# A change to a kernel

A Trainium2 kernel in raw Bass. Each change is traced through the code before it is run; then its result is given, and at the end why.

## The inputs

The reference program's inputs, by name, type and shape:

~~~text
x: float32 [4096, 512]
adj: int32 [4096, 4096]
L0_gnn_Wq: float32 [512, 512]
L0_gnn_bq: float32 [512]
L0_gnn_Wk: float32 [512, 512]
L0_gnn_bk: float32 [512]
L0_gnn_Wv: float32 [512, 512]
L0_gnn_bv: float32 [512]
L0_gnn_Wo: float32 [512, 512]
L0_gnn_bo: float32 [512]
L0_gnn_W1: float32 [2048, 512]
L0_gnn_b1: float32 [2048]
L0_gnn_W2: float32 [512, 2048]
L0_gnn_b2: float32 [512]
L0_gnn_ln1_g: float32 [512]
L0_gnn_ln1_b: float32 [512]
L0_gnn_ln2_g: float32 [512]
L0_gnn_ln2_b: float32 [512]
~~~

## The kernel

This version passes the check below. Parts that the changes do not touch are left out, as marked.

~~~python
import numpy as np
import concourse.bass as bass
from concourse import mybir
from contextlib import ExitStack
F32 = mybir.dt.float32
F32R = mybir.dt.float32r
BF16 = mybir.dt.bfloat16
F16 = mybir.dt.float16
I32 = mybir.dt.int32
U32 = mybir.dt.uint32
ALU = mybir.AluOpType
ACT = mybir.ActivationFunctionType
AX = mybir.AxisListType
P = 128
N = 4096
D = 512
H = 8
DK = D // H
# ... lines 19 to 21 left out
CD = D // P
CF = F // P
QT = 64
T = N // QT
HP = H // 2
VW = 2 * DK + 1
KVW = D + HP * VW
G = 512
NG = N // G
TG = G // P
TQ = G // QT
RF = 256
NF = N // RF
TF = RF // P
CK = 2
KEYS = CK * P
MASKED = -8e9
RESET = 1e30
# ... lines 40 to 42 left out
NB = 6
ROUNDS = (T * (N // KEYS) + NB - 1) // NB
IMAX = (ROUNDS + 2) * NB
# ... lines 46 to 50 left out
SPAN = ITEMS * KEYS
W = SPAN // P
WIDE = W + CELL
BLOCKS = (ROUNDS * NB + NB + ITEMS - 1) // ITEMS
FILL = -(-(BLOCKS * SPAN + WIDE) // (2 * P)) * 2
DUMP = FILL * P
REC_K, REC_ADJ, REC_REL, REC = 0, CK, 2 * CK, 3 * CK
def wait_alone(engine, passed, *waits):
# ... lines 59 to 65 stand in the diff
        ps = lambda name, shape: ctx.enter_context(nc.psum_tensor(f"qkv_{name}", shape, F32))
        with ExitStack() as loaded:
            raw = lambda name, cols: loaded.enter_context(nc.sbuf_tensor(f"qkv_{name}", [P, CD, cols], F32))
            w = [raw(f"w_{n}", D) for n in "qkv"]
            x = [raw(f"x_{b}", G) for b in range(2)]
        w_low = [sb(f"w_low_{n}", [P, CD, D], F32R) for n in "qkv"]
        x_low = [sb(f"x_low_{b}", [P, CD, G], F32R) for b in range(2)]
# ... lines 73 to 79 stand in the diff
        kv = [sb(f"kv_{b}", [P, TG, KVW]) for b in range(2)]
        ADJ = 4
        adj = sb("adj", [P, ADJ, B, QT], I32)
        own = sb("own", [P, T])
        below = sb("below", [P, P])
        ident = sb("ident", [P, P])
        dump = sb("dump", [P, T])
        weight = sb("weight", [P, B])
        cell = sb("cell", [P, T])
        iota_item = sb("iota_item", [P, IMAX])
        ones = sb("ones", [P, P])
        red = sb("red", [P, 2, TQ, B])
        found = sb("found", [P, TQ, B])
        heavy = sb("heavy", [P, TQ, B])
        word = sb("word", [P, T, 2])
        cnt = sb("cnt", [P, T])
        gi = sb("gi", [P, T], I32)
        gf = sb("gf", [P, T])
        cum = sb("cum", [P, T])
        place = sb("place", [P, TQ])
        filled = sb("filled", [P, TQ])
        index = sb("index", [P, T], I32)
        diag = sb("diag", [T, T])
        end = sb("end", [T, 1])
        past = sb("past", [T, IMAX])
        rnd = sb("rnd", [P, IMAX // NB])
# ... lines 106 to 109 left out
        part = lambda n, cols: room[:, n * WIDE:n * WIDE + cols]
        cells = room[:, 0:2 * WIDE].rearrange("p (w k) -> p w k", k=2)
        low = [part(2 + n, WIDE) for n in range(2)]
        top = [part(4 + n, WIDE) for n in range(2)]
        since = [part(6 + n, WIDE) for n in range(2)]
        z = [part(8 + n, W) for n in range(8)]
        rec = room[:, 16 * WIDE:16 * WIDE + REC * W // CK].bitcast(I32).rearrange("p (w r) -> p w r", r=REC)
        it_f = it_tile[:, :].bitcast(F32)
# ... lines 118 to 124 stand in the diff
        zeroed = sem("zeroed")
        zeros_out = sem("zeros_out")
        q_sum, q_done = sem("q_sum"), sem("q_done")
        kv_sum, kv_done = sem("kv_sum"), sem("kv_done")
        bias_done = sem("bias_done")
# ... lines 130 to 132 left out
        adj_in = [sem(f"adj_in_{b}") for b in range(ADJ)]
        red_done = sem("red_done")
        cnt_done = sem("cnt_done")
        base_done = sem("base_done")
        placed = sem("placed")
# ... lines 138 to 143 stand in the diff
        passed = sem("passed")
        block = ctx.enter_context(nc.Block())
# ... lines 146 to 158 stand in the diff
                sp.dma_start(adj[:, t % ADJ, :, :], a["adj_tab"][t * N:(t + 1) * N, :].rearrange("(p b) q -> p b q", b=B))\
                    .then_inc(adj_in[t % ADJ], 16)
                if t == ADJ - 1:
                    sp.wait_ge(zeroed, 1)
                    for n in range(4):
                        sp.dma_start(cell_tab[n * (DUMP // 4):(n + 1) * (DUMP // 4), :].rearrange("(p f) a -> p (f a)", p=P),
                                     q[0][:, :, :, :].rearrange("p t c q -> p (t c q)")[:, 0:FILL // 2]).then_inc(zeros_out, 16)
            sp.wait_ge(counted, 1)
            sp.wait_ge(scattered, 16 * T)
            count = sp.value_load(blocks[0:1, 0:1], min_val=1, max_val=BLOCKS)
            with sp.Fori(0, count) as k:
                wait_alone(sp, passed, (cells_free, k + 1))
                sp.dma_start(cells[:, 0:W, :], cell_tab[bass.ds(k * SPAN, SPAN), :].rearrange("(p f) a -> p f a", p=P))\
                    .then_inc(cells_in, 16)
                sp.dma_start(cells[:, W:WIDE, :],
                             cell_tab[bass.ds(k * SPAN + W, SPAN), :].rearrange("(p f) a -> p f a", p=P)[:, 0:CELL, :])\
                    .then_inc(cells_in, 16)
                wait_alone(sp, passed, (rec_done, k + 1))
                sp.dma_start(rec_tab[bass.ds(k * (SPAN // CK), SPAN // CK), :].rearrange("(p f) r -> p (f r)", p=P),
                             rec[:, :, :].rearrange("p f r -> p (f r)")).then_inc(rec_out, 16)
            for b in range(2):
                sp.wait_ge(q_out[b], 16 * NG // 2)
# ... lines 181 to 186 stand in the diff
                    at = D + c * VW + DK
                    pool.memset(kv[b][:, :, at:at + 1], 1.0).then_inc(zeroed, 1)
            pool.wait_ge(zeros_out, 16 * 4)
            def scatter(n):
                wait_alone(pool, passed, (placed, n + 1))
                for t in range(n * TQ, (n + 1) * TQ):
                    pool.indirect_dma_start(out=cell_tab, out_offset=bass.IndirectOffsetOnAxis(ap=index[:, t:t + 1].bitcast(U32), axis=0),
                                            in_=word[:, t, :], in_offset=None).then_inc(scattered, 16)
            def load(g):
                wait_alone(pool, passed, (kv_sum, (g - 1) * 2 * TG))
                pool.dma_start(x[g % 2][:, :, :], a["xT"][:, g * G:(g + 1) * G].rearrange("(c p) n -> p c n", p=P))\
                    .then_inc(x_in[g % 2], 16)
            def split(g):
                b = g % 2
                wait_alone(pool, passed, (x_high_done, g + 1))
                pool.tensor_tensor(x_low[b][:, :, :], x[b][:, :, :], x_high[b][:, :, :].bitcast(F32), ALU.subtract)\
                    .then_inc(x_low_done, 1)
            for g in range(2, NG):
                load(g)
                if g >= 3:
                    scatter(g - 3)
# ... lines 208 to 217 stand in the diff
            TERMS = [(i, l, k) for i in range(CD) for l, k in PASSES]
            def sums(n):
                pe.wait_ge(cnt_done, n + 1)
                tiles = slice(n * TQ, (n + 1) * TQ)
# ... lines 222 to 230 stand in the diff
                for c in range(CD):
                    chunk(g * CHUNKS + c)
                    if g == 0 and c == 0:
                        pe.wait_ge(w_low_done, 1)
                    if g or c >= 2:
                        pe.wait_ge(q_done, g * CD + c - 1)
# ... lines 237 to 240 left out
                for t in range(TG):
                    for n in range(2):
                        at = 2 * t + n
# ... lines 244 to 249 stand in the diff
                            mm = pe.matmul(kv_ps[:, at % 4, :], row_part(b, l)[:, i, t * P:(t + 1) * P], weight_part(1 + n, k)[:, i, :],
                                           start=(i, l, k) == TERMS[0], stop=n == 1 and (i, l, k) == TERMS[-1])
                        if n == 0:
                            mm = pe.matmul(kv_ps[:, at % 4, :], pick[:, :], bk_parts[:, :], start=False, stop=True)
# ... lines 254 to 264 stand in the diff
                act.dma_start(x[g % 2][:, :, :], a["xT"][:, g * G:(g + 1) * G].rearrange("(c p) n -> p c n", p=P))\
                    .then_inc(x_first[g], 16)
            load(0)
            load(1)
            for dst, name in zip((own, below, ident, dump, weight, cell, iota_item), CONSTS):
                act.dma_start(dst[:, :], a[name]).then_inc(c_in, 16)
            def split(g):
                if g < 2:
                    act.wait_ge(x_first[g], 16)
                else:
# ... lines 275 to 289 stand in the diff
                    act.wait_ge(q_out[b], g // 2 * 16)
                for c in range(CD):
                    act.wait_ge(q_sum, g * CD + c + 1)
                    act.activation(q[b][:, :, c, :], q_ps[:, c % 2, :].rearrange("p (t q) -> p t q", q=QT),
                                   ACT.Identity, bias=bq[:, c:c + 1]).then_inc(q_done, 1)
                act.wait_ge(q_done, (g + 1) * CD)
                act.dma_start(q_tab[g * TQ * P:(g + 1) * TQ * P, :].rearrange("(t p) f -> p t f", p=P),
                              q[b][:, :, :, :].rearrange("p t c q -> p t (c q)")).then_inc(q_out[b], 16)
                if g and g + 1 < NG:
                    split(g + 1)
                if g >= 2:
# ... lines 301 to 306 stand in the diff
                    pairs = kv[b][:, t, D:KVW].rearrange("p (c v) -> p c v", v=VW)
                    heads = kv_ps[:, (at + 1) % 4, :].rearrange("p (c j d) -> p c j d", j=2, d=DK)
                    act.activation(pairs[:, :, 0:DK], heads[:, :, 0, :], ACT.Copy)
                    act.activation(pairs[:, :, DK + 1:VW], heads[:, :, 1, :], ACT.Copy).then_inc(kv_done, 1)
                act.wait_ge(kv_done, (g + 1) * 2 * TG)
# ... lines 312 to 317 stand in the diff
            def link(ins):
                nonlocal at
                at = at + 1
                ins.then_inc(chain, 1)
                dve.wait_ge(chain, at)
            link(dve.memset(ones[:, :], 1.0))
            link(dve.memset(pick[:, :].bitcast(F32), 0.0))
# ... lines 325 to 332 stand in the diff
                   .then_inc(x_low_done, 1)
            split(0)
            for n in range(3):
# ... lines 336 to 343 stand in the diff
                   .then_inc(red_done, 1)
            def marks(n):
                tiles = slice(n * TQ, (n + 1) * TQ)
                dve.wait_ge(red_done, (n + 1) * TQ)
                link(dve.scalar_tensor_tensor(found[:, :, :], red[:, n % 2, :, :], 0.0, own[:, tiles].unsqueeze(2).broadcast_to([P, TQ, B]),
                                              op0=ALU.not_equal, op1=ALU.max))
                link(dve.tensor_reduce(cnt[:, tiles], found[:, :, :], AX.X, ALU.add))
                dve.sem_inc(cnt_done, 1)
                link(dve.tensor_tensor(heavy[:, :, :], found[:, :, :], weight[:, :].unsqueeze(1).broadcast_to([P, TQ, B]), ALU.mult))
# ... lines 353 to 355 left out
            def starts(n):
                tiles = slice(n * TQ, (n + 1) * TQ)
                lower, total = (l_ps[:, 0, n * 2 * TQ + k * TQ:n * 2 * TQ + (k + 1) * TQ] for k in range(2))
                dve.wait_ge(base_done, n + 1)
                link(dve.tensor_scalar(gi[:, tiles], total, float(KEYS - 1), None, op0=ALU.add))
                link(dve.tensor_scalar(gi[:, tiles], gi[:, tiles], KEYS.bit_length() - 1, None, op0=ALU.arith_shift_right))
                link(dve.tensor_copy(gf[:, tiles], gi[:, tiles]))
                link(dve.tensor_tensor_scan(cum[:, tiles], ones[:, 0:TQ], gf[:, tiles], cum[:, n * TQ - 1:n * TQ] if n else 0.0,
                                            op0=ALU.mult, op1=ALU.add))
                link(dve.tensor_tensor(gf[:, tiles], cum[:, tiles], gf[:, tiles], ALU.subtract))
                link(dve.scalar_tensor_tensor(place[:, :], gf[:, tiles], float(KEYS), lower, op0=ALU.mult, op1=ALU.add))
                link(dve.tensor_scalar(filled[:, :], cnt[:, tiles], 0.0, None, op0=ALU.is_gt))
                link(dve.scalar_tensor_tensor(place[:, :], place[:, :], float(CELL), dump[:, tiles], op0=ALU.add, op1=ALU.subtract))
# ... lines 369 to 377 stand in the diff
            starts(NG - 1)
            link(dve.tensor_tensor(diag[:, :], cum[0:T, :], ident[0:T, 0:T], ALU.mult))
            link(dve.tensor_reduce(end[:, :], diag[:, :], AX.X, ALU.add))
            link(dve.tensor_scalar(past[:, :], iota_item[0:T, :], end[:, 0:1], None, op0=ALU.is_ge))
            dve.sem_inc(past_done, 1)
            last = cum[:, T - 1:T]
            link(dve.tensor_scalar(rnd[:, :], iota_item[:, 0:IMAX:NB], last, None, op0=ALU.is_lt))
            link(dve.tensor_reduce(need[:, 0:1], rnd[:, :], AX.X, ALU.add))
            link(dve.tensor_copy(rounds[:, 0:1], need[:, 0:1]))
            link(dve.tensor_scalar(rounds[:, 1:2], need[:, 0:1], -1.0, None, op0=ALU.add))
            link(dve.tensor_scalar(need[:, 1:2], need[:, 0:1], float(NB), float(NB), op0=ALU.mult, op1=ALU.add))
            link(dve.tensor_scalar(blk[:, :], iota_item[:, 0:IMAX:ITEMS], need[:, 1:2], None, op0=ALU.is_lt))
            link(dve.tensor_reduce(need[:, 1:2], blk[:, :], AX.X, ALU.add))
# ... lines 391 to 405 stand in the diff
                nonlocal at
                at = k * LINKS + links_from
                links = 0
# ... lines 409 to 415 left out
                do(dve.scalar_tensor_tensor(since[0], cells[:, :, 1], 0.0, iota_item[:, 1:WIDE + 1], op0=ALU.is_gt, op1=ALU.mult))
                lows, tops, begun = cells[:, :, 0], cells[:, :, 1], since[0]
                lo, turn = 0, 0
                for step in (1, 2, 4, 8, 16):
                    here, back = slice(lo + step, WIDE), slice(lo, WIDE - step)
                    new_low, new_top, new_begun = low[turn], top[turn], since[1 - turn]
                    do(dve.scalar_tensor_tensor(new_low[:, here], tops[:, here], 0.0, lows[:, back], op0=ALU.is_equal, op1=ALU.mult))
# ... lines 423 to 426 left out
                    lo, turn = lo + step, 1 - turn
                do(dve.tensor_tensor(z0, iota_item[:, CELL + 1:WIDE + 1], begun[:, CELL:], ALU.subtract))
# ... lines 429 to 431 left out
                do(dve.scalar_tensor_tensor(i3, i3, -1.0, i1, op0=ALU.mult, op1=ALU.add))
                do(dve.tensor_scalar(i4, i3, 2, 0x333333, op0=ALU.logical_shift_right, op1=ALU.bitwise_and))
                do(dve.tensor_scalar(i3, i3, 0x333333, None, op0=ALU.bitwise_and))
                do(dve.scalar_tensor_tensor(i3, i3, 1.0, i4, op0=ALU.mult, op1=ALU.add))
                do(dve.tensor_scalar(i4, i3, 4, None, op0=ALU.logical_shift_right))
                do(dve.scalar_tensor_tensor(i3, i3, 1.0, i4, op0=ALU.mult, op1=ALU.add))
# ... lines 438 to 440 left out
                do(dve.tensor_tensor(z6, z5, i4, ALU.mult))
# ... lines 442 to 448 left out
                do(dve.scalar_tensor_tensor(i4, i4, 1.0, i3, op0=ALU.mult, op1=ALU.add))
                do(dve.tensor_tensor(z7, z0, i4, ALU.is_ge))
                do(dve.tensor_tensor(z5, z5, z7, ALU.add))
                do(dve.tensor_tensor(z7, z7, i4, ALU.mult))
                do(dve.tensor_tensor(z6, z6, z7, ALU.max))
                do(dve.tensor_tensor(z0, z0, z6, ALU.subtract))
                do(dve.tensor_scalar(i3, i2, SUB * (CELL // SUB - 1), None, op0=ALU.logical_shift_left))
                do(dve.tensor_tensor(i1, i1, i3, ALU.bitwise_or))
                do(dve.tensor_scalar(i3, z5, float(SUB), None, op0=ALU.mult))
# ... lines 458 to 460 left out
                for n in range(SUB - 1):
                    do(dve.tensor_scalar(i3, z6.bitcast(I32), 23, 23, op0=ALU.logical_shift_right, op1=ALU.logical_shift_left))
                    do(dve.scalar_tensor_tensor(z4, z0, n + 0.5, z3, op0=ALU.is_gt, op1=ALU.mult))
                    do(dve.tensor_tensor(z6, z6, z4, ALU.subtract))
                do(dve.tensor_scalar(i3, z6.bitcast(I32), 23, None, op0=ALU.logical_shift_right))
                do(dve.tensor_scalar(z4, z6, 0.0, None, op0=ALU.is_gt))
                do(dve.scalar_tensor_tensor(z5, z5, float(SUB), i3, op0=ALU.mult, op1=ALU.add))
                do(dve.tensor_scalar(i3, i2, SUB, P - 1, op0=ALU.logical_shift_right, op1=ALU.bitwise_and))
                do(dve.scalar_tensor_tensor(z5, i3, float(CELL), z5, op0=ALU.mult, op1=ALU.add))
                do(dve.scalar_tensor_tensor(z1, z5, -126.0, z4, op0=ALU.add, op1=ALU.mult))
                do(dve.tensor_scalar(i3, i2, SUB + P.bit_length() - 1, None, op0=ALU.logical_shift_right))
                do(dve.tensor_copy(z2, i3))
                part = lambda c: rec[:, :, c:c + CK]
                pairs = lambda ap: ap.rearrange("p (f c) -> p f c", c=CK)
                do(dve.tensor_scalar(part(REC_K), pairs(z1), -1.0, None, op0=ALU.add))
                do(dve.scalar_tensor_tensor(z3, z2, -float(QT), z1, op0=ALU.mult, op1=ALU.add))
                do(dve.scalar_tensor_tensor(z3, z3, float(QT), z4, op0=ALU.add, op1=ALU.mult))
                do(dve.tensor_scalar(part(REC_REL).bitcast(F32), pairs(z3), -1.0, None, op0=ALU.add))
                do(dve.scalar_tensor_tensor(z2, z2, float(N), z1, op0=ALU.mult, op1=ALU.add))
                do(dve.scalar_tensor_tensor(z2, z2, float(-1 - (T + 1) * N), z4, op0=ALU.add, op1=ALU.mult))
                do(dve.tensor_scalar(part(REC_ADJ), pairs(z2), float(T * N), None, op0=ALU.add))
                assert links == LINKS, links
                dve.sem_inc(rec_done, 1)
                dve.wait_ge(rec_out, k * 16 + 16)
# ... lines 485 to 503 stand in the diff
        maskT = ring("maskT", R2, [P, CK, 2, QT], BF16)
        kT = ring("kT", R2, [P, HP, KEYS])
        s = ring("s", R2, [P, HP, KEYS])
        pT = sb("pT", [P, U, HB * CK, P])
        gmax = ring("gmax", NB, [P, HP])
        mrun = ring("mrun", NB, [P, HP])
        mdiff = ring("mdiff", NB, [P, HP])
        negm = ring("negm", NB, [P, HP])
        alpha = ring("alpha", NB, [P, HP])
        orun = ring("orun", R3, [P, HP, DK + 1])
        tr_ps = ps("tr_ps", [P, BANK])
        s_ps = ps("s_ps", [P, R2, U, BANK])
# ... lines 516 to 522 stand in the diff
        maskT_done = sem("maskT_done")
        tr_done, tr_read = sem("tr_done"), sem("tr_read")
        s_done = sem("s_done")
        max_done = sem("max_done")
        stat_done = sem("stat_done")
        alpha_done = sem("alpha_done")
        p_done = sem("p_done")
        pT_done, pT_read = sem("pT_done"), sem("pT_read")
# ... lines 531 to 537 stand in the diff
        class Item:
            def __init__(self, k, b):
                self.k, self.b = k + b // NB, b % NB
                self.i = self.k * NB + self.b
                self.uses = self.k * 16 + 16
            def ahead(self, n):
                return Item(self.k, self.b + n)
            def reused(self, n):
                return not (isinstance(self.i, int) and self.i < n)
# ... lines 547 to 551 left out
            with engine.Fori(1, count) as k:
                for b in range(NB):
                    step(Item(k, b))
# ... lines 555 to 562 stand in the diff
                return tab[bass.ds(first, P), :]
            def load_rec(it):
                if it.reused(NB):
                    wait_alone(sp, passed,
                               (maskT_done, it.i - NB + 1),
                               (kv_in[it.b], it.k * (16 * CK)))
                sp.dma_start(rec[it.b][:, :], rec_tab[bass.ds(it.i * P, P), :]).then_inc(rec_in[it.b], 16)
            def load_q(it):
                if it.reused(R3):
                    wait_alone(sp, passed, (s_done, it.i - R3 + 1))
                sp.dma_start(qT[it.b % R3][:, :, :].rearrange("p c q -> p (c q)"), rows(q_tab, it)).then_inc(q_in[it.b % R3], 16)
            def store(it):
                if it.reused(1):
                    wait_alone(sp, passed, (ctx_stored, it.i * 16))
                wait_alone(sp, passed, (o_done, it.i + 1))
                sp.dma_start(rows(ctx_out, it), orun[it.b % R3][:, :, :].rearrange("p h d -> p (h d)")).then_inc(ctx_stored, 16)
            def step(it):
                load_q(it.ahead(Q_AHEAD))
# ... lines 581 to 591 stand in the diff
                load_rec(Item(0, b))
            each_step(sp, step, count)
# ... lines 594 to 600 stand in the diff
                wait_alone(sp, passed, (q_in[b], count * (NB // R3 * 16) + (16 * len(range(b, Q_AHEAD, R3)))))
        @block.gpsimd
        def _(pool):
            count = pool.value_load(rounds[0:1, 0:1], min_val=2, max_val=ROUNDS)
            def gather(out, src, index, **bounds):
                return pool.indirect_dma_start(out=out, out_offset=None, in_=src,
                                               in_offset=bass.IndirectOffsetOnAxis(ap=index.bitcast(U32), axis=0), **bounds)
            def load_adj(it):
                wait_alone(pool, passed, (rec_in[it.b], it.uses))
                if it.reused(R3):
                    wait_alone(pool, passed, (maskT_done, it.i - R3 + 1))
                for c in range(CK):
# ... lines 613 to 620 stand in the diff
                    gather(kv[it.b][:, c, :], kv_tab, rec[it.b][:, REC_K + c:REC_K + c + 1],
                           bounds_check=N - 1, oob_is_err=False).then_inc(kv_in[it.b], 16)
            def step(it):
                load_adj(it.ahead(ADJ_AHEAD))
                load_kv(it.ahead(KV_AHEAD))
# ... lines 626 to 629 left out
            for b in range(R3):
                wait_alone(pool, passed, (adj_in[b], count * (NB // R3 * 16 * CK) + 16 * CK * len(range(b, ADJ_AHEAD, R3))))
            for b in range(NB):
                wait_alone(pool, passed, (kv_in[b], count * (16 * CK) + 16 * CK * len(range(b, KV_AHEAD, NB))))
        @block.tensor
        def _(pe):
            pe.wait_ge(const_in, 32)
            pe.wait_ge(init, 3)
            count = pe.value_load(rounds[0:1, 0:1], min_val=2, max_val=ROUNDS)
            def keysT(it, u):
                if u == 0:
                    pe.wait_ge(kv_in[it.b], it.uses * CK)
                if u or it.reused(1):
                    pe.wait_ge(tr_read, it.i * U + u)
                for n in range(HB * CK):
                    at, c = (u * HB + n // CK) * P, n % CK
                    mm = pe.transpose(tr_ps[:, n * P:(n + 1) * P], kv[it.b][:, c, at:at + P], ident[:, :])
                mm.then_inc(tr_done, 1)
            def scores(it):
# ... lines 649 to 652 left out
                if it.reused(R2):
                    pe.wait_ge(p_done, (it.i - R2 + 1) * U)
                for c in range(CK):
# ... lines 656 to 701 left out
        def _(act):
            act.wait_ge(const_in, 32)
            count = act.value_load(rounds[0:1, 0:1], min_val=2, max_val=ROUNDS)
            def keysT(it, u):
                act.wait_ge(tr_done, it.i * U + u + 1)
                if u == 0 and it.reused(R2):
                    act.wait_ge(s_done, it.i - R2 + 1)
                act.activation(kT[it.b % R2][:, u * HB:(u + 1) * HB, :].rearrange("p c k -> p (c k)"), tr_ps[:, :], ACT.Copy)\
                   .then_inc(tr_read, 1)
            def probs(it):
                act.wait_ge(stat_done, it.i + 1)
                if it.reused(NB):
                    act.wait_ge(o_done, it.i - NB + 1)
                act.activation(alpha[it.b][:, :], mdiff[it.b][:, :], ACT.Exp, scale=SCALE).then_inc(alpha_done, 1)
                if it.reused(R2):
# ... lines 717 to 723 left out
            def probT(it, j):
                act.wait_ge(pT_done, it.i * U + j + 1)
                if it.reused(1):
                    act.wait_ge(pv_done, (it.i - 1) * U + j + 1)
                act.activation(pT[:, j, :, :].rearrange("p c q -> p (c q)"), pT_ps[:, j, :], ACT.Copy).then_inc(pT_read, 1)
            def step(it):
                keysT(it.ahead(3), 0)
                probT(it, 0)
                probT(it, 1)
                keysT(it.ahead(3), 1)
                probs(it.ahead(1))
            for b in range(3):
                for u in range(U):
                    keysT(Item(0, b), u)
            probs(Item(0, 0))
# ... lines 739 to 746 stand in the diff
            dve.wait_ge(const_in, 32)
            dve.tensor_copy(ident_b[:, :], ident[:, :]).then_inc(init, 1)
            count = dve.value_load(rounds[0:1, 0:1], min_val=2, max_val=ROUNDS)
            STAT, MASK, FADE = 3, CK, 1
            PER = STAT + MASK + FADE
            AHEAD = 3 * MASK + 2 * STAT
            def link(ins, at):
                ins.then_inc(chain, 1)
                dve.wait_ge(chain, at)
            def masks(it, at):
                dve.wait_ge(rec_in[it.b], it.uses)
                dve.wait_ge(adj_in[it.b % R3], it.use(R3) * (16 * CK))
                if it.reused(1):
                    dve.wait_ge(maskT_done, it.i)
                for c in range(CK):
                    dve.scalar_tensor_tensor(sums[:, c, :], iota[:, :], rec[it.b][:, REC_REL + c:REC_REL + c + 1].bitcast(F32),
                                             adj[it.b % R3][:, c, :], op0=ALU.is_equal, op1=ALU.add).then_inc(chain, 1)
                dve.wait_ge(chain, at + CK)
                if it.reused(R2):
                    dve.wait_ge(s_done, it.i - R2 + 1)
                dve.tensor_scalar(maskT[it.b % R2][:, :, :, :], sums[:, :, :].unsqueeze(2).broadcast_to([P, CK, 2, QT]), 0.0, MASKED,
                                  op0=ALU.is_equal, op1=ALU.mult).then_inc(maskT_done, 1)
            def stats(it, at):
                old, new = mrun[(it.b - 1) % NB][:, :], mrun[it.b][:, :]
                reset = it_reset[:, bass.ds(it.i, 1)]
                wait_alone(dve, passed, (s_done, it.i + 1))
                if it.reused(NB):
# ... lines 774 to 778 left out
                dve.scalar_tensor_tensor(mdiff[it.b][:, :], old, reset, new, op0=ALU.add, op1=ALU.subtract).then_inc(chain, 1)
                link(dve.tensor_scalar(negm[it.b][:, :], new, -SCALE, None, op0=ALU.mult), at + 3)
                dve.sem_inc(stat_done, 1)
# ... lines 782 to 804 left out
def feed_forward(nc, x_rows, ctx_rows, weights, rest, vec, raw, xr, b_v, b_1, ident_in, out):
    with ExitStack() as ctx:
        sb = lambda name, shape, dt=F32: ctx.enter_context(nc.sbuf_tensor(f"ff_{name}", shape, dt))
        sem = lambda name: ctx.enter_context(nc.semaphore(f"ff_{name}"))
        ps = lambda name, shape: ctx.enter_context(nc.psum_tensor(f"ff_{name}", shape, F32))
        ident = sb("ident", [P, P])
# ... lines 811 to 827 left out
        zero = sb("zero", [P, 1])
# ... lines 829 to 832 left out
        c_in, cx_in, x_in, stored = sem("c_in"), sem("cx_in"), sem("x_in"), sem("stored")
# ... lines 834 to 848 left out
        passed = sem("passed")
        block = ctx.enter_context(nc.Block())
        first = lambda g: isinstance(g, int) and g == 0
        FB = BANK // RF
        HB1 = CF // FB
        TB = CD // FB
        SLICE = CD * D
# ... lines 856 to 869 left out
        def _(sp):
            rows = lambda ap, g: ap[bass.ds(g * RF, RF), :].rearrange("(t p) f -> p t f", p=P)
            def load_cx(g):
                if not first(g):
                    wait_alone(sp, passed, (cn_done, g))
                tiles = ctx_rows[bass.ds(g * (2 * RF), 2 * RF), :].rearrange("(t n j q) f -> n q t j f", n=2, j=2, q=QT)
                for n in range(2):
                    for t in range(TF):
                        sp.dma_start(cx[n * QT:(n + 1) * QT, t, :, :, :].rearrange("q j c v -> q j (c v)"), tiles[n, :, t, :, :]).then_inc(cx_in, 16)
            def load_x(g):
                if not first(g):
                    wait_alone(sp, passed, (h1_done, g * TF))
                sp.dma_start(xr[:, :, :], rows(x_rows, g)).then_inc(x_in, 16)
            def store(g, b):
                wait_alone(sp, passed, (ob_done, (g + 1) * TF))
# ... lines 885 to 887 left out
            sp.dma_start(ident[:, :], ident_in).then_inc(c_in, 16)
            sp.dma_start(bv[:, :], b_v).then_inc(c_in, 16)
            sp.dma_start(b1[:, :], b_1).then_inc(c_in, 16)
# ... lines 891 to 901 left out
        def _(pe):
            pe.wait_ge(c_in, 16 * 3)
# ... lines 904 to 915 left out
            def part(n, k):
# ... lines 917 to 982 left out
        def _(act):
            act.wait_ge(c_in, 16 * 3)
            act.wait_ge(eps_set, 2)
            def split(i):
                n, s = SLICES[i]
                act.activation(high[n][:, s * SLICE:(s + 1) * SLICE], weights[n][:, s * SLICE:(s + 1) * SLICE], ACT.Copy)\
                   .then_inc(high_done, 1)
# ... lines 990 to 1001 left out
            def hidden(g, n):
# ... lines 1003 to 1007 left out
                for j in range(FB):
                    f, cols = n * FB + j, slice(j * RF, (j + 1) * RF)
# ... lines 1010 to 1012 left out
                act.activation(hid[0][:, n % RING, :], raw[n % 2], ACT.Copy).then_inc(hh_done, 1)
# ... lines 1014 to 1040 left out
        def _(dve):
            dve.memset(eps[:, :], EPS).then_inc(eps_set, 1)
            dve.memset(zero[:, :], 0.0).then_inc(eps_set, 1)
            dve.wait_ge(c_in, 16 * 3)
            CH = 3
            def split(i):
                n, s = SLICES[i]
                cols = slice(s * SLICE, (s + 1) * SLICE)
                dve.wait_ge(high_done, i + 1)
                dve.tensor_tensor(rest[n][:, cols], weights[n][:, cols], high[n][:, cols].bitcast(F32), ALU.subtract)\
                   .then_inc(rest_done, 1)
# ... lines 1052 to 1075 left out
            def add_sums(g, kind, t, b):
                rows = (xr, h1[b])[kind][:, t, :]
                dve.tensor_tensor(rows, rows, vec[:, (BO, B2)[kind], :], ALU.add).then_inc(added, 1)
# ... lines 1079 to 1084 left out
            def stats(g, kind, t, b):
# ... lines 1086 to 1088 left out
                wait_alone(dve, passed, (bn_done, norm_at(g, kind, t) + 1))
                dve.bn_aggr(mv[:, kind, t, :], bn[:, kind, t, :]).then_inc(var_done, 1)
            def norm(g, kind, t, b):
# ... lines 1092 to 1094 left out
                def link(ins):
                    nonlocal at
                    at = at + 1
                    ins.then_inc(chain, 1)
                    dve.wait_ge(chain, at)
# ... lines 1100 to 1103 left out
                dve.tensor_tensor(h1[b][:, t, :], rows, vec[:, shift, :], ALU.add).then_inc(done, 1)
# ... lines 1105 to 1109 left out
            def hidden(g, n):
                dve.wait_ge(hh_done, g * HB1 + n + 1)
                dve.tensor_tensor(hid[1][:, n % RING, :], raw[n % 2], hid[0][:, n % RING, :].bitcast(F32),
                                  ALU.subtract).then_inc(hl_done, 1)
# ... lines 1114 to 1135 left out
            split(0)
            divide(0, 0)
            transposed(0, 0)
            for i in range(1, ready(1)):
                split(i)
# ... lines 1141 to 1151 left out
def layer(nc, a):
    dram = lambda name, shape, dt=F32: nc.dram_tensor(name, shape, dt, kind="Internal").ap()
    q_tab = dram("q_tab", [T * P, HP * QT])
    kv_tab = dram("kv_tab", [N, KVW])
    cell_tab = dram("cell_tab", [DUMP + T * P, 2])
    rec_tab = dram("rec_tab", [BLOCKS * SPAN // CK, REC], I32)
    ctx_rows = dram("ctx_rows", [T * P, HP * (DK + 1)])
    with ExitStack() as ctx:
        sb = lambda name, shape, dt: ctx.enter_context(nc.sbuf_tensor(name, shape, dt))
# ... lines 1161 to 1176 stand in the diff
        feed_forward(nc, a["x"], ctx_rows, w, rest, vec, raw, xr, a["bv"], a["b1"], a["ident"], a["out"])
def constants():
    p = np.arange(P)
    t = np.arange(T)
    own = p[:, None] * B // QT == t[None, :]
    return {
        "ident": np.eye(P, dtype=np.float32),
        "iota": np.tile(np.arange(QT, dtype=np.float32), (P, 1)),
        "iota_item": np.tile(np.arange(IMAX, dtype=np.float32), (P, 1)),
# ... lines 1186 to 1191 left out
def kernel(**inputs):
# ... lines 1193 to 1195 left out
    given = {k.removeprefix("L0_gnn_"): np.asarray(v) for k, v in inputs.items()}
    names = {"bq": "bq", "bk": "bk", "bv": "bv", "bo": "bo", "b1": "b1", "b2": "b2",
             "g1": "ln1_g", "be1": "ln1_b", "g2": "ln2_g", "be2": "ln2_b"}
    arrays = {k: np.ascontiguousarray(given[v]) for k, v in names.items()}
    for k, v in {"wqT": "Wq", "wkT": "Wk", "wvT": "Wv", "woT": "Wo", "w1T": "W1", "w2T": "W2", "xT": "x"}.items():
        arrays[k] = np.ascontiguousarray(given[v].T)
    for k in ("bq", "bv", "b1"):
        arrays[k] = np.ascontiguousarray(arrays[k].reshape(-1, P).T)
    arrays["x"] = np.ascontiguousarray(given["x"])
    adj = given["adj"].reshape(T, QT, N).transpose(0, 2, 1).reshape(T * N, QT)
    arrays["adj_tab"] = np.concatenate([adj, np.zeros((1, QT), adj.dtype)])
    arrays |= constants()
    nc = bacc.Bacc("TRN2", target_bir_lowering=False, num_devices=1)
    args = {k: nc.dram_tensor(f"in_{k}", v.shape, _mybir.dt.from_np(v.dtype), kind="ExternalInput").ap()
            for k, v in arrays.items()}
    args["out"] = nc.dram_tensor("out_rows", [N, D], F32, kind="ExternalOutput").ap()
    layer(nc, args)
    r = run_bass_kernel_spmd(nc, [{f"in_{k}": v for k, v in arrays.items()}], core_ids=[0])
    return r.results[0]["out_rows"]
~~~

## The check

Each version is built for the chip and then run in the instruction-level simulator with its race detector on. The run must end, and the outputs must be finite and agree with the reference within bounds. A version can fail by a data race, a semaphore race, a deadlock, NaN or inf, wrong values, a read of memory that it has not written, or a refusal by the build. The simulator fills memory that was never written with NaN and refuses most reads of bytes that still belong to an earlier tile.

## Change 1, to the kernel above

~~~diff
--- before.py
+++ after.py
@@ -59,7 +59,7 @@
     for semaphore, value in waits:
         engine.wait_ge(semaphore, value)
         engine.sem_inc(passed, 1)
-def project_and_list(nc, a, q_tab, kv_tab, cell_tab, rec_tab, it_tile, it_reset, rounds):
+def project_and_list(nc, a, q_tab, kv_tab, cell_tab, rec_tab, it_tile, it_reset, rounds, early, zero):
     with ExitStack() as ctx:
         sb = lambda name, shape, dt=F32: ctx.enter_context(nc.sbuf_tensor(f"qkv_{name}", shape, dt))
         sem = lambda name: ctx.enter_context(nc.semaphore(f"qkv_{name}"))
@@ -73,7 +73,7 @@
         w_high = [sb(f"w_high_{n}", [P, CD, D], F32R) for n in "qkv"]
         x_high = [sb(f"x_high_{b}", [P, CD, G], F32R) for b in range(2)]
         bq = sb("bq", [P, CD])
-        bk = sb("bk", [P, D])
+        bk = sb("bk", [QT, D])
         bk_parts = sb("bk_parts", [QT, D], F32R)
         pick = sb("pick", [QT, P], F32R)
         q = [sb(f"q_{b}", [P, TQ, HP, QT]) for b in range(2)]
@@ -118,7 +118,9 @@
         q_ps = ps("q_ps", [P, 2, G])
         kv_ps = ps("kv_ps", [P, 4, D])
         l_ps = ps("l_ps", [P, 2, BANK])
-        w_in, c_in = sem("w_in"), sem("c_in")
+        w_in = [sem(f"w_in_{n}") for n in "qkv"]
+        b_in, c_in = sem("b_in"), sem("c_in")
+        early_in, zero_set = sem("early_in"), sem("zero_set")
         x_in = [sem(f"x_in_{b}") for b in range(2)]
         q_out = [sem(f"q_out_{b}") for b in range(2)]
         kv_out = [sem(f"kv_out_{b}") for b in range(2)]
@@ -138,6 +140,7 @@
         scattered = sem("scattered")
         past_done, tile_sum, tile_read = sem("past_done"), sem("tile_sum"), sem("tile_read")
         counted = sem("counted")
+        it_done = sem("it_done")
         cells_free, cells_in = sem("cells_free"), sem("cells_in")
         rec_done, rec_out = sem("rec_done"), sem("rec_out")
         chain = sem("chain")
@@ -146,13 +149,13 @@
         CONSTS = ("own", "below", "ident", "dump", "weight", "cell", "iota_item")
         TILES = [(n, min(n + BANK, IMAX)) for n in range(0, IMAX, BANK)]
         CHUNKS = 3 * CD
-        SUMS = {10 * (n + 1) + 6: n for n in range(NG)}
+        SUMS = {10 * (n + 1) + 4: n for n in range(NG)}
+        PAST = {88: 0, 89: 1, 92: 2}
+        PAST_READ = {90: 0, 92: 1, 94: 2}
         @block.sync
         def _(sp):
             for n, name in enumerate(("wqT", "wkT", "wvT")):
-                sp.dma_start(w[n][:, :, :], a[name].rearrange("(c p) o -> p c o", p=P)).then_inc(w_in, 16)
-            sp.dma_start(bq[:, :], a["bq"]).then_inc(w_in, 16)
-            sp.dma_start(bk[:, :], a["bk"].rearrange("(a o) -> a o", a=1).broadcast_to([P, D])).then_inc(w_in, 16)
+                sp.dma_start(w[n][:, :, :], a[name].rearrange("(c p) o -> p c o", p=P)).then_inc(w_in[n], 16)
             for t in range(T):
                 if t >= ADJ:
                     wait_alone(sp, passed, (red_done, t - ADJ + 1))
@@ -181,6 +184,9 @@
                 sp.wait_ge(kv_out[b], 16 * NG // 2)
         @block.gpsimd
         def _(pool):
+            pool.dma_start(bq[:, :], a["bq"]).then_inc(b_in, 16)
+            for row in (0, 32):
+                pool.dma_start(bk[row:row + 1, :], a["bk"].rearrange("(a o) -> a o", a=1)).then_inc(b_in, 16)
             pool.memset(q[0][:, :, :, :], 0.0).then_inc(zeroed, 1)
             for b in range(2):
                 for c in range(HP):
@@ -208,10 +214,24 @@
                 split(g)
             for n in range(NG - 3, NG):
                 scatter(n)
+            pool.wait_ge(tile_read, len(TILES))
+            pool.tensor_scalar(it_f, it_f, float(T - 1), None, op0=ALU.min).then_inc(it_done, 1)
+            pool.memset(it_reset[:, 0:1], 0.0).then_inc(it_done, 1)
+            pool.wait_ge(it_done, 2)
+            pool.tensor_tensor(it_reset[:, 1:IMAX], it_f[:, 1:IMAX], it_f[:, 0:IMAX - 1], ALU.subtract).then_inc(it_done, 1)
+            pool.wait_ge(it_done, 3)
+            pool.tensor_scalar(it_reset[:, :], it_reset[:, :], -RESET, None, op0=ALU.mult).then_inc(it_done, 1)
+            pool.tensor_scalar(it_tile[:, :], it_f, float(P), None, op0=ALU.mult).then_inc(it_done, 1)
+            for b in range(2):
+                pool.wait_ge(q_out[b], 16 * NG // 2)
+                pool.wait_ge(kv_out[b], 16 * NG // 2)
+            for buffer in zero:
+                pool.memset(buffer, 0.0).then_inc(zero_set, 1)
+            pool.wait_ge(zero_set, len(zero))
+            pool.wait_ge(it_done, 5)
             pool.wait_ge(scattered, 16 * T)
         @block.tensor
         def _(pe):
-            pe.wait_ge(bias_done, 4)
             PASSES = ((0, 0), (1, 0), (0, 1))
             weight_part = lambda n, k: (w_high[n][:, :, :], w_low[n][:, :, :])[k]
             row_part = lambda b, k: (x_high[b][:, :, :], x_low[b][:, :, :])[k]
@@ -222,9 +242,17 @@
                 at = n * 2 * TQ
                 pe.matmul(l_ps[:, 0, at:at + TQ], below[:, :], cnt[:, tiles], start=True, stop=True)
                 pe.matmul(l_ps[:, 0, at + TQ:at + 2 * TQ], ones[:, :], cnt[:, tiles], start=True, stop=True).then_inc(base_done, 1)
+            def items(n):
+                lo, hi = TILES[n]
+                pe.wait_ge(past_done, 1)
+                if n == 2:
+                    pe.wait_ge(tile_read, 1)
+                pe.matmul(l_ps[:, 1 - n % 2, 0:hi - lo], ones[0:T, :], past[:, lo:hi], start=True, stop=True).then_inc(tile_sum, 1)
             def chunk(n):
                 if n in SUMS:
                     sums(SUMS[n])
+                if n in PAST:
+                    items(PAST[n])
             def group(g):
                 b = g % 2
                 pe.wait_ge(x_low_done, g + 1)
@@ -244,6 +272,8 @@
                         chunk(g * CHUNKS + CD + at)
                         if g == 0 and t == 0:
                             pe.wait_ge(w_low_done, n + 2)
+                            if n == 0:
+                                pe.wait_ge(bias_done, 4)
                         if at >= 4 or g:
                             pe.wait_ge(kv_done, g * 2 * TG + at - 3)
                         for i, l, k in TERMS:
@@ -254,11 +284,6 @@
                         mm.then_inc(kv_sum, 1)
             for g in range(NG):
                 group(g)
-            pe.wait_ge(past_done, 1)
-            for n, (lo, hi) in enumerate(TILES):
-                if n:
-                    pe.wait_ge(tile_read, n)
-                pe.matmul(l_ps[:, 1, 0:hi - lo], ones[0:T, :], past[:, lo:hi], start=True, stop=True).then_inc(tile_sum, 1)
         @block.scalar
         def _(act):
             def load(g):
@@ -275,15 +300,20 @@
                     act.wait_ge(x_in[g % 2], g // 2 * 16)
                 act.activation(x_high[g % 2][:, :, :], x[g % 2][:, :, :], ACT.Copy).then_inc(x_high_done, 1)
             split(0)
-            act.wait_ge(w_in, 16 * 5)
             for n in range(3):
+                act.wait_ge(w_in[n], 16)
                 act.activation(w_high[n][:, :, :], w[n][:, :, :], ACT.Copy).then_inc(w_high_done, 1)
             split(1)
             act.wait_ge(bias_done, 1)
+            act.wait_ge(b_in, 16 * 3)
             for row in (0, 32):
                 act.activation(bk_parts[row:row + 1, :], bk[row:row + 1, :], ACT.Copy).then_inc(bias_done, 1)
             act.wait_ge(zeroed, 1 + 2 * HP)
             act.wait_ge(zeros_out, 16 * 4)
+            def items(n):
+                lo, hi = TILES[n]
+                act.wait_ge(tile_sum, n + 1)
+                act.activation(it_f[:, lo:hi], l_ps[:, 1 - n % 2, 0:hi - lo], ACT.Copy).then_inc(tile_read, 1)
             def group(g):
                 b = g % 2
                 if g >= 2:
@@ -301,6 +331,8 @@
                     act.wait_ge(kv_out[b], g // 2 * 16)
                 for t in range(TG):
                     at = g * 2 * TG + 2 * t
+                    if g * CHUNKS + CD + 2 * t in PAST_READ:
+                        items(PAST_READ[g * CHUNKS + CD + 2 * t])
                     act.wait_ge(kv_sum, at + 1)
                     act.activation(kv[b][:, t, 0:D], kv_ps[:, at % 4, :], ACT.Copy).then_inc(kv_done, 1)
                     act.wait_ge(kv_sum, at + 2)
@@ -312,6 +344,9 @@
                 act.dma_start(kv_tab[g * G:(g + 1) * G, :].rearrange("(t p) f -> p t f", p=P), kv[b][:, :, :]).then_inc(kv_out[b], 16)
             for g in range(NG):
                 group(g)
+            for dst, src in early:
+                act.dma_start(dst, src).then_inc(early_in, 16)
+            act.wait_ge(early_in, 16 * len(early))
         @block.vector
         def _(dve):
             at = 0
@@ -325,8 +360,6 @@
             link(dve.memset(bk_parts[:, :].bitcast(F32), 0.0))
             link(dve.tensor_copy(pick[0:1, :], ones[0:1, :]))
             dve.tensor_copy(pick[32:33, :], ones[32:33, :]).then_inc(bias_done, 1)
-            dve.wait_ge(bias_done, 3)
-            dve.tensor_tensor(bk_parts[32:33, :], bk[32:33, :], bk_parts[32:33, :].bitcast(F32), ALU.subtract).then_inc(bias_done, 1)
             def split(g):
                 dve.wait_ge(x_high_done, g + 1)
                 dve.tensor_tensor(x_low[g][:, :, :], x[g][:, :, :], x_high[g][:, :, :].bitcast(F32), ALU.subtract)\
@@ -336,8 +369,6 @@
                 dve.wait_ge(w_high_done, n + 1)
                 dve.tensor_tensor(w_low[n][:, :, :], w[n][:, :, :], w_high[n][:, :, :].bitcast(F32), ALU.subtract)\
                    .then_inc(w_low_done, 1)
-            split(1)
-            dve.wait_ge(c_in, 16 * len(CONSTS))
             def flags(t):
                 dve.wait_ge(adj_in[t % ADJ], t // ADJ * 16 + 16)
                 dve.tensor_reduce(red[:, t // TQ % 2, t % TQ, :], adj[:, t % ADJ, :, :], AX.X, ALU.max, apply_absolute_value=True)\
@@ -369,9 +400,16 @@
                 link(dve.tensor_tensor(place[:, :], place[:, :], filled[:, :], ALU.mult))
                 link(dve.tensor_tensor(index[:, tiles], place[:, :], dump[:, tiles], ALU.add))
                 dve.sem_inc(placed, 1)
+            for t in range(ADJ):
+                flags(t)
+            dve.wait_ge(bias_done, 3)
+            dve.tensor_tensor(bk_parts[32:33, :], bk[32:33, :], bk_parts[32:33, :].bitcast(F32), ALU.subtract).then_inc(bias_done, 1)
+            split(1)
+            dve.wait_ge(c_in, 16 * len(CONSTS))
             for n in range(NG):
                 for i in range(TQ):
-                    flags(n * TQ + i)
+                    if n * TQ + i >= ADJ:
+                        flags(n * TQ + i)
                     if n and i == TQ - 2:
                         starts(n - 1)
                 marks(n)
@@ -391,15 +429,6 @@
             link(dve.tensor_copy(blocks[:, :], need[:, 1:2]))
             dve.sem_inc(counted, 1)
             dve.sem_inc(cells_free, 1)
-            for n, (lo, hi) in enumerate(TILES):
-                dve.wait_ge(tile_sum, n + 1)
-                link(dve.tensor_copy(it_f[:, lo:hi], l_ps[:, 1, 0:hi - lo]))
-                dve.sem_inc(tile_read, 1)
-            link(dve.memset(it_reset[:, 0:1], 0.0))
-            link(dve.tensor_tensor(it_reset[:, 1:IMAX], it_f[:, 1:IMAX], it_f[:, 0:IMAX - 1], ALU.is_equal))
-            link(dve.scalar_tensor_tensor(it_reset[:, :], it_f[:, :], T - 0.5, it_reset[:, :], op0=ALU.is_gt, op1=ALU.max))
-            link(dve.tensor_scalar(it_reset[:, :], it_reset[:, :], -1.0, RESET, op0=ALU.add, op1=ALU.mult))
-            link(dve.tensor_scalar(it_tile[:, :], it_f, float(T - 1), float(P), op0=ALU.min, op1=ALU.mult))
             count = dve.value_load(blocks[0:1, 0:1], min_val=1, max_val=BLOCKS)
             links_from, LINKS = at, 90
             def decode(k):
@@ -485,19 +514,19 @@
                 dve.sem_inc(cells_free, 1)
             with dve.Fori(0, count) as k:
                 decode(k)
-def attend(nc, early, adj_tab, q_tab, kv_tab, rec_tab, it_tile, it_reset, rounds, ctx_out, ident_in, iota_in):
+def attend(nc, adj_tab, q_tab, kv_tab, rec_tab, it_tile, it_reset, rounds, ctx_out, ident_in, iota_in):
     with ExitStack() as ctx:
         sb = lambda name, shape, dt=F32: ctx.enter_context(nc.sbuf_tensor(f"att_{name}", shape, dt))
         ring = lambda name, n, shape, dt=F32: [sb(f"{name}_{b}", shape, dt) for b in range(n)]
         ps = lambda name, shape: ctx.enter_context(nc.psum_tensor(f"att_{name}", shape, F32))
         sem = lambda name: ctx.enter_context(nc.semaphore(f"att_{name}"))
         sems = lambda name, n: [sem(f"{name}_{b}") for b in range(n)]
+        kv = ring("kv", NB, [P, CK, KVW])
         ident = sb("ident", [P, P])
         ident_b = sb("ident_b", [P, P], BF16)
         iota = sb("iota", [P, QT])
         R2, R3 = 2, 3
         rec = ring("rec", NB, [P, REC], I32)
-        kv = ring("kv", NB, [P, CK, KVW])
         adj = ring("adj", R3, [P, CK, QT], I32)
         qT = ring("qT", R3, [P, HP, QT])
         sums = sb("sums", [P, CK, QT])
@@ -516,7 +545,7 @@
         pT_ps = ps("pT_ps", [P, U, BANK])
         o_ps = ps("o_ps", [P, BANK])
         values_of = lambda m: o_ps[:, m * (DK + 1):(m + 1) * (DK + 1)]
-        const_in, early_in = sem("const_in"), sem("early_in")
+        const_in = sem("const_in")
         rec_in, kv_in = sems("rec_in", NB), sems("kv_in", NB)
         adj_in, q_in = sems("adj_in", R3), sems("q_in", R3)
         ctx_stored = sem("ctx_stored")
@@ -531,7 +560,6 @@
         pv_done = sem("pv_done")
         o_done = sem("o_done")
         init = sem("init")
-        kv_set = sem("kv_set")
         chain = sem("chain")
         passed = sem("passed")
         block = ctx.enter_context(nc.Block())
@@ -555,8 +583,6 @@
         REC_AHEAD, KV_AHEAD, ADJ_AHEAD, Q_AHEAD = NB + 2, NB - 1, NB - 1, R3
         @block.sync
         def _(sp):
-            sp.dma_start(ident[:, :], ident_in).then_inc(const_in, 16)
-            sp.dma_start(iota[:, :], iota_in).then_inc(const_in, 16)
             count = sp.value_load(rounds[0:1, 0:1], min_val=2, max_val=ROUNDS)
             def rows(tab, it):
                 first = sp.value_load(it_tile[0:1, bass.ds(it.i, 1)], min_val=0, max_val=(T - 1) * P)
@@ -581,11 +607,11 @@
                 if it.reused(1):
                     store(Item(it.k - 1 if it.b == 0 else it.k, NB - 1 if it.b == 0 else it.b - 1))
                 load_rec(it.ahead(REC_AHEAD))
-                if not it.reused(1):
-                    for dst, src in early:
-                        sp.dma_start(dst, src).then_inc(early_in, 16)
             for b in range(NB):
                 load_rec(Item(0, b))
+                if b == 1:
+                    sp.dma_start(ident[:, :], ident_in).then_inc(const_in, 16)
+                    sp.dma_start(iota[:, :], iota_in).then_inc(const_in, 16)
                 if b < Q_AHEAD:
                     load_q(Item(0, b))
             for b in range(NB, REC_AHEAD):
@@ -594,7 +620,6 @@
             last = sp.value_load(rounds[0:1, 1:2], min_val=1, max_val=ROUNDS - 1)
             store(Item(last, NB - 1))
             wait_alone(sp, passed, (ctx_stored, count * (16 * NB)))
-            sp.wait_ge(early_in, 16 * len(early))
             for b in range(NB):
                 wait_alone(sp, passed, (rec_in[b], count * 16 + 16 * len(range(b, REC_AHEAD, NB))))
             for b in range(R3):
@@ -613,8 +638,6 @@
                     gather(adj[it.b % R3][:, c, :], adj_tab, rec[it.b][:, REC_ADJ + c:REC_ADJ + c + 1]).then_inc(adj_in[it.b % R3], 16)
             def load_kv(it):
                 wait_alone(pool, passed, (rec_in[it.b], it.uses))
-                if not it.reused(NB):
-                    wait_alone(pool, passed, (kv_set, it.i + 1))
                 if it.reused(NB):
                     wait_alone(pool, passed, (pv_done, (it.i - NB + 1) * U))
                 for c in range(CK):
@@ -739,8 +762,6 @@
             each_step(act, step, count)
         @block.vector
         def _(dve):
-            for b in range(NB):
-                dve.memset(kv[b][:, :, :], 0.0).then_inc(kv_set, 1)
             dve.memset(mrun[NB - 1][:, :], 0.0).then_inc(init, 1)
             dve.memset(orun[R3 - 1][:, :, :], 0.0).then_inc(init, 1)
             dve.wait_ge(init, 2)
@@ -1161,16 +1182,23 @@
         it_tile = sb("it_tile", [P, IMAX], I32)
         it_reset = sb("it_reset", [P, IMAX], F32)
         rounds = sb("rounds", [P, 2], I32)
-        project_and_list(nc, a, q_tab, kv_tab, cell_tab, rec_tab, it_tile, it_reset, rounds)
         sizes = (("woT", CD, CD * D), ("w1T", CD, CD * F), ("w2T", CF, CF * D))
+        def later(held, name):
+            vec = held.enter_context(nc.sbuf_tensor(f"{name}_vec", [P, 6, D], F32))
+            w = [held.enter_context(nc.sbuf_tensor(f"{name}_{part}", [P, cols], F32)) for part, _, cols in sizes]
+            return vec, w
+        with ExitStack() as held:
+            vec, w = later(held, "early")
+            kv = [held.enter_context(nc.sbuf_tensor(f"early_kv_{b}", [P, CK, KVW], F32)) for b in range(NB)]
+        early = [(raw[:, :].rearrange("p (c o) -> p c o", c=c), a[name].rearrange("(c p) o -> p c o", p=P))
+                 for raw, (name, c, _) in zip(w, sizes)]
+        early += [(vec[:, n, :], a[name].rearrange("(a o) -> a o", a=1).broadcast_to([P, D]))
+                  for n, name in enumerate(("bo", "g1", "be1", "b2", "g2", "be2"))]
+        project_and_list(nc, a, q_tab, kv_tab, cell_tab, rec_tab, it_tile, it_reset, rounds, early, [b[:, :, :] for b in kv])
+        with ExitStack() as loaded:
+            vec, w = later(loaded, "kept")
+            attend(nc, a["adj_tab"], q_tab, kv_tab, rec_tab, it_tile, it_reset, rounds, ctx_rows, a["ident"], a["iota"])
         vec = sb("vec", [P, 6, D], F32)
-        with ExitStack() as loaded:
-            w = [loaded.enter_context(nc.sbuf_tensor(f"w_{name}", [P, cols], F32)) for name, _, cols in sizes]
-            early = [(raw[:, :].rearrange("p (c o) -> p c o", c=c), a[name].rearrange("(c p) o -> p c o", p=P))
-                     for raw, (name, c, _) in zip(w, sizes)]
-            early += [(vec[:, n, :], a[name].rearrange("(a o) -> a o", a=1).broadcast_to([P, D]))
-                      for n, name in enumerate(("bo", "g1", "be1", "b2", "g2", "be2"))]
-            attend(nc, early, a["adj_tab"], q_tab, kv_tab, rec_tab, it_tile, it_reset, rounds, ctx_rows, a["ident"], a["iota"])
         rest = [sb(f"rest_{name}", [P, cols], F32R) for name, _, cols in sizes]
         raw = [it_tile[:, b * BANK:(b + 1) * BANK].bitcast(F32) for b in range(2)]
         xr = it_reset[:, 0:TF * D].rearrange("p (t d) -> p t d", d=D)
~~~

### Trace

1. Hunks in order. `project_and_list` gains `early, zero`. `bk` becomes `[QT, D]`, with rows 0 and 32 loaded on the Pool queue. `w_in` splits into three, and `b_in`, `early_in`, `zero_set` and `it_done` are new. `SUMS` moves to 10(n+1)+4, and `PAST`/`PAST_READ` are added. The item sums go inside PE's last group, their evacuation goes to Act, and the `it_reset`/`it_tile` arithmetic goes to Pool. The `bias_done >= 4` wait moves later. DVE runs four `flags` first, then bias and `split(1)`. Act issues the early loads. Pool zeroes the future `kv`. `attend` loses the early loads and `kv_set`, allocates `kv` first, and moves the `ident`/`iota` loads. `layer` uses three overlaid allocations.

2. Addresses, relative to the end of `rounds`. `vec` is 6*512*4 = 12288 B and `woT` is 8192 B. F is left out; with F = 2048, `w1T` and `w2T` are 32768 B each, giving 86016 B. Six `kv` buffers of 2*1028*4 = 8224 B end at 135360. In the project phase `w_low`/`x_low` lie over `w`/`x` to 40960. `w_high` ends at 65536, `x_high` at 81920, `bq` at 81936, `bk` at 84000, `bk_parts` at 86048, `pick` at 86560, `q` at 102944 and `kv` at 135840. So the early loads cover weights, rows, biases and most of `bk_parts`. The zeroing covers the `bk_parts` tail, `pick`, `q` and most of `kv`. `adj` and the later buffers start beyond both. `room`'s declaration is left out.

3. Can an early DMA overwrite a live operand? Act reaches `for dst, src in early` after `act.wait_ge(kv_done, (g + 1) * 2 * TG)` for g = 7. Those Act reads waited for the last `kv_sum`, 64. PE matmuls complete in program order, so every read of the weights, `x_high`, `x_low` and `bk_parts` is over. Pool's `split(7)` wrote `x_low` before the `x_low_done` that PE waited on. DVE's use of `bk` precedes `bias_done` 4, which PE also waited on. `bq` is read by Act, whose `q_done` wait covers it. The loads have no live victim.

4. Can the zeroing overwrite `q`, `kv` or `pick`? Pool waits `q_out[b]` and `kv_out[b]` at 16*8//2 = 64, which is four DMAs each, the full total. The last kv store was issued after the last `kv_sum`, so PE has finished with `pick` and `bk_parts`. The zero source read from `q[0]` finished at `pool.wait_ge(zeros_out, 16 * 4)`. Early loads end where the zeroing starts.

5. Do the attend addresses match? `later(loaded, "kept")` repeats the same allocations, then `kv = ring("kv", ...)` comes first in `attend`, before `ident`. The bytes written as `early_kv_b` are therefore `att_kv_b`. Act waits `early_in` for 16*9, and Pool waits `zero_set` for 6, before the block ends. After attend, `vec = sb("vec", ...)` takes the same first place and `rest` lies over `w`, element for element. Thus removing `kv_set` and the old `early_in` wait leaves no unwritten read.

6. Biases. Three DMAs give `b_in` 48, and Act waits 16*3. DVE's pick copy gives `bias_done` 1, Act's two copies give 3, and DVE's subtract gives 4. PE waits 4 at g = 0, t = 0, n = 0, before the first matmul that uses `pick`. Only rows 0 and 32 of `bk` are read. Act's `bq` read comes after its `b_in` wait. The earlier q matmuls are covered by `x_low_done` and `w_low_done >= 1`.

7. DVE's new order. `flags(0..3)` need only the first four adj loads, which wait for nothing. The loop skips those four, so `red_done` still reaches 8 per group. Could Pool's `split(2)` supply the second `x_low_done` count in place of DVE's `split(1)`? Pool's needs `x_high_done` 3. Act performs that split within group 1 after `q_sum`, which PE gives only after `x_low_done >= 2`. The order is forced. `c_in` is waited before `marks`, and PE's use of `below` follows `cnt_done`.

8. Item sums. ROUNDS = 1029//6 = 171 and IMAX = 1038, so there are three tiles: 512, 512 and 14. Chunks run 0..95. `SUMS` are 14, 24, ..., 84, all reached; 84 precedes 88. PE at 88 waits `past_done`, which needs `starts(7)` and base sum 8 from chunk 84, nothing later. Act reads at 90, 92 and 94 are group 7, t = 1, 2, 3, all matched. Act at 90 needs tile sum 1 from chunk 88; at 92 it needs 2 from chunk 89; at 94 it needs 3 from chunk 92. PE at 92 waits `tile_read` 1, which Act gives at t = 1 after only chunks 88 and 89. No cycle appears.

9. PSUM banks. Tile 0 uses bank 1, tile 1 bank 0, tile 2 bank 1. Tile 1 replaces the base sums in bank 0, whose last DVE reads in `starts(7)` are linked before `past_done`. Tile 2 follows Act's read of tile 0. Does `sums(n)` at its earlier place meet DVE reading `starts(n-1)` in bank 0? `cnt_done` n+1 is raised in `marks(n)`, after `starts(n - 1)` at i = 6. The Trainium skill's rule of guarding by bank holds here.

10. Pool's scatter chain: `split(7)` follows `scatter(4)`, which needs base sum 5 at chunk 54, in group 4. `starts(4)` runs at DVE's n = 5. PE reaches group 4 without `split(7)`. This closes as well.

11. Pool arithmetic. All operands are SBUF, which suits the skill's statement that GpSimd cannot touch PSUM. The skill also warns that consecutive Pool instructions do not order the cores. Here dependent ones wait `it_done`: min and memset give 2, subtract gives 3, then the scaling and the `it_tile` conversion are independent of one another. The conversion overwrites `it_f` in place, after the subtract's reads.

12. Values. Clipping to 63 makes differences past the end 0, as the old `max` did. Every tile has at least one item because `own` is ORed in, so a new tile gives 1 and -1e30. Item 0 changes: formerly -1e30, now -0. Is that wrong? `mrun[NB-1]` and `orun[R3-1]` are memset to 0. With the maximum starting at 0, alpha is at most 1 times a zero accumulator. All probabilities share one offset, which cancels in the division. An entirely masked row gives exp of about -1e9, which is 0, until a later item supplies keys. The exact maximum instruction is left out, but `mdiff = old + reset - new` agrees.

13. `ident` and `iota` still raise `const_in` to 32, and PE, Act and DVE wait on it before use. Moving the loads after two record loads creates no dependency of those loads on the consumers.

14. Nothing found survives. The riskiest accesses are the early DMA and the memsets over project buffers; the final `kv_done` wait and the full `q_out`/`kv_out` waits close them. Residual risk lies in left-out lines and the changed first reset. The forecast is a pass.

Verdict before the run: it passes the check (chance of passing: 83 in 100).

### Result

The version read memory that it had not written, or went out of bounds.

~~~text
RuntimeError: Attempt to read data for sbuf tensor kept_woT (id: 70) accessed memory that's potentially conflicting with
  - early_woT (line 1188, 
~~~

## Trying a fix

The message, cut after `early_woT`, refuses a read through `kept_woT` of bytes written through `early_woT`; id 70 belongs to `kept_woT`, line 1188 to `early_woT`. The change made `later(held, "early")` the target of Act's loads, then rebound `w` with `later(loaded, "kept")`; `feed_forward` reads that second handle. The addresses agree, but the simulator also tells tensors apart, so step 5's equality of addresses is not enough. `vec = sb("vec", ...)` repeats the slip. Readers therefore need the writing handles, while the later allocations still reserve the bytes. Keeping the `early` allocation open instead would stop the project buffers from sharing its space.

~~~diff
--- before.py
+++ after.py
@@ -515,5 +515,5 @@
             with dve.Fori(0, count) as k:
                 decode(k)
-def attend(nc, adj_tab, q_tab, kv_tab, rec_tab, it_tile, it_reset, rounds, ctx_out, ident_in, iota_in):
+def attend(nc, kv, adj_tab, q_tab, kv_tab, rec_tab, it_tile, it_reset, rounds, ctx_out, ident_in, iota_in):
     with ExitStack() as ctx:
         sb = lambda name, shape, dt=F32: ctx.enter_context(nc.sbuf_tensor(f"att_{name}", shape, dt))
@@ -522,5 +522,5 @@
         sem = lambda name: ctx.enter_context(nc.semaphore(f"att_{name}"))
         sems = lambda name, n: [sem(f"{name}_{b}") for b in range(n)]
-        kv = ring("kv", NB, [P, CK, KVW])
+        ring("kv", NB, [P, CK, KVW])
         ident = sb("ident", [P, P])
         ident_b = sb("ident_b", [P, P], BF16)
@@ -1197,7 +1197,7 @@
         project_and_list(nc, a, q_tab, kv_tab, cell_tab, rec_tab, it_tile, it_reset, rounds, early, [b[:, :, :] for b in kv])
         with ExitStack() as loaded:
-            vec, w = later(loaded, "kept")
-            attend(nc, a["adj_tab"], q_tab, kv_tab, rec_tab, it_tile, it_reset, rounds, ctx_rows, a["ident"], a["iota"])
-        vec = sb("vec", [P, 6, D], F32)
+            later(loaded, "kept")
+            attend(nc, kv, a["adj_tab"], q_tab, kv_tab, rec_tab, it_tile, it_reset, rounds, ctx_rows, a["ident"], a["iota"])
+        sb("vec", [P, 6, D], F32)
         rest = [sb(f"rest_{name}", [P, cols], F32R) for name, _, cols in sizes]
         raw = [it_tile[:, b * BANK:(b + 1) * BANK].bitcast(F32) for b in range(2)]
~~~

Weights, vectors and the six `kv` buffers are now written and read through one handle each, and the unused allocations keep every address and the space total unchanged. The passing version already read `w` after its allocation had closed, with `rest` over it, so closed handles are usable. The remaining risk is a fault in `feed_forward` that the refused read hid, or an allocation whose start differs. A pass is likely. Chance of passing: 84 in 100.

The patched version passed the check.

The run confirms that shared handles pass the check; the patched version was not run on a chip. Addresses, loads and order are unchanged, so the patch only quiets the check and gives up no overlap. The `vec` and `kv` hunks were not tested alone.

## Why change 1 failed

The deciding rule comes from the check: it "refuses most reads of bytes that still belong to an earlier tile", so ownership follows the tensor written through. Before the change these lines were safe because the weights were loaded and read through one `w`, and one `vec`, while DVE zeroed `kv` through `attend`'s own handles.

By the code, the weights lie where the second allocation points. A chip would read the right bytes (not run); only the checker objects.

The trace in hindsight. Step 5 went wrong. It asked "Do the attend addresses match?", found the layouts equal, and concluded that there is "no unwritten read". The question left out was under which name the bytes had been written. The order of the lines in `layer` gives the answer: `early` captures its handles before the names `vec` and `w` are bound again.

Step 14 then named the early DMAs as riskiest for what they might overwrite, and never for who reads them. The byte totals of step 2, 86016 and 135360, recount correctly given its assumed F = 2048. The round count and `IMAX` of step 8, 171 and 1038, recount correctly too. The patched version keeps that layout and changes the handles alone.

To carry over. When a change preloads a buffer in one scope and reads it in a later one, check that writer and reader use the same tensor handle; for most reads, equal addresses under a second allocation do not satisfy this simulator.
